# Transformer decoder layer with three attention blocks, feed-forward and routed experts

A Trainium2 kernel in raw Bass, and a series of changes to it. Each change is traced through the code, then its result is given.

`steps()` sorts the stages of all eight batches by a due time into one list, `STEPS`, and the printed tensor, vector and scalar engine loops walk that list in order. Projections land in a ring of `RO` = 2 PSUM banks. The tensor engine raises `out_full` once per slot of `OUT`, the vector engine drains the slot and raises `out_free`, and `out_slot` keeps the tensor engine at most two slots ahead. Cross and self scores use four score banks, and the first block's scores and all probability transposes use two `pt` banks; `score_full` and `pt_full` mark them filled. SBUF buffers such as `QTa`, `keysT`, `x2T` and `OTc` hold one, two or four batches in turn, and explicit waits, counted through tables such as `OUT` and `SCORED`, keep a writer behind the earlier readers.

## The inputs

The reference program's inputs, by name, type and shape:

~~~text
x: float32 [8, 112, 256]
ctx_1024: float32 [8, 375, 256]
mask_Bx1x1xS2_ff0: float32 [8, 1, 1, 375]
L0_attn_W1: float32 [256, 256]
L0_attn_b1: float32 [256]
L0_attn_W2: float32 [256, 256]
L0_attn_b2: float32 [256]
L0_attn_W3: float32 [256, 256]
L0_attn_b3: float32 [256]
L0_attn_W4: float32 [256, 256]
L0_attn_b4: float32 [256]
L0_xattn_cq_w: float32 [256, 256]
L0_xattn_cq_b: float32 [256]
L0_xattn_ck_w: float32 [256, 256]
L0_xattn_ck_b: float32 [256]
L0_xattn_cv_w: float32 [256, 256]
L0_xattn_cv_b: float32 [256]
L0_xattn_co_w: float32 [256, 256]
L0_xattn_co_b: float32 [256]
L0_xattn_co_g: float32 [256]
L0_xattn_co_be: float32 [256]
L0_xattn_sq_w: float32 [256, 256]
L0_xattn_sq_b: float32 [256]
L0_xattn_sk_w: float32 [256, 256]
L0_xattn_sk_b: float32 [256]
L0_xattn_sv_w: float32 [256, 256]
L0_xattn_sv_b: float32 [256]
L0_xattn_so_w: float32 [256, 256]
L0_xattn_so_b: float32 [256]
L0_xattn_so_g: float32 [256]
L0_xattn_so_be: float32 [256]
L0_xattn_fi_w: float32 [256, 1024]
L0_xattn_fi_b: float32 [1024]
L0_xattn_fo_w: float32 [1024, 256]
L0_xattn_fo_b: float32 [256]
L0_xattn_fo_g: float32 [256]
L0_xattn_fo_be: float32 [256]
L0_ffn_centroids: float32 [8, 256]
L0_ffn_gamma: float32 [8, 256]
L0_ffn_beta: float32 [8, 256]
L0_ffn_W1: float32 [8, 1024, 256]
L0_ffn_b1: float32 [8, 1024]
L0_ffn_W2: float32 [8, 256, 1024]
L0_ffn_b2: float32 [8, 256]
~~~

## The kernel

This version passes the check below. Parts that the changes do not touch are left out, as marked.

~~~python
import numpy as np
import concourse.bass as bass
from concourse import mybir
from contextlib import ExitStack, nullcontext
F32 = mybir.dt.float32
I32 = mybir.dt.int32
U32 = mybir.dt.uint32
ALU = mybir.AluOpType
ACT = mybir.ActivationFunctionType
AX = mybir.AxisListType
B, S, D, KX = 8, 112, 256, 375
H, HD = 16, 16
F, E = 1024, 8
C = D // 128
FC = F // 128
FEED = [((0, 1), 34.09), ((2, 3), 39.15), ((4, 5), 45.43), ((6,), 49.62), ((7,), 52.39)]
FN = max(len(batches) for batches, _ in FEED) * S
KP, KC = 125, 3
HG = 4
NG = H // HG
GROUPS = B * NG
HB = 128 // HD
VW = 3 * D // 2
EXTRA = (B * S - 1) // 128
TILES = E + EXTRA
XW = D + 4
ALPHA, TOKEN, MEAN, RSTD = range(D, XW)
NR = 6
RS, RP, RO = 4, 2, 2
EPS = 1e-5
FAR = 4096.0
RT = 4
ROUNDS = FC // RS
COLS = dict(b1=0, b2=2, b3=4, cqb=6, ckb=8, cvb=10, sqb=12, skb=14, svb=16, fib=18, cog=26, cobe=28,
            sog=30, sobe=32, gamma=34, beta=50, moeb1=66, cent=130)
NCOLS = 146
ROWS = ["b4", "cob", "cog", "cobe", "sob", "sog", "sobe", "fob", "fog", "fobe"]
WEIGHTS = ["W1", "W2", "W3", "W4", "cq", "ck", "cv", "co", "sq", "sk", "sv", "so"]
FIRST_START = (0.04, 0.04, 2, 2.72, 7.08, 8.99, 14.85, 18.96)
FIRST = {"aqk": -9.03, "av": -7.45, "as": -7.93, "at": -6.87, "apv": -5.86, "ay": -4.85, "ab": -3.9, "ax": -2.83}
CONTEXT_START = (-1.96, 4.6, 8.05, 13.28, 15.83, 20.93, 23.52, 28.12)
CONTEXT = {"ck": (-1.7, -1.7), "cv": (-1.7, -1.7, -1.7)}
CROSS = {"cq": (-1.54,), "cy": (6.2,), "cb": (7.2,),
         "cx": (8.5,)}
CROSS_GROUP = {"cn": (0.6,), "ct": (1.0, 1.0, 1.03)}
CROSS_HALF = (3.4, 5.4)
SCORES = -0.3
HEADS = (-0.18, -0.04, 0.0, 0.0)
SELF_START = (11.0, 15.0, 19.0, 23.0, 27.0, 31.0, 35.0, 38.95)
SELF_PACE = (1.0, 1.11, 1.0, 1.0, 1.0, 1.0, 1.0, 0.94)
SELF = {"sqk": (0.28,), "sv": (3.48,), "sy": (8.2,),
        "sb": (9.0,), "sx": (10.0,)}
SELF_GROUP = {"ss": 2.01, "sn": 2.6, "st": 3.08}
SELF_HALF = (5.1, 7.1)
FEED_STAGES = {"f1": 0.48, "f2": 1.7, "zf": 2.59, "zb": 3.99, "zn": 4.65, "zx": 4.74, "sc": 5.75, "rk": 6.76}
SEND = (40.92, 41.81, 45.97, 47.66, 55.71, 55.45, 56.62, 58.26)
def steps():
    due = []
    for u in range(B):
        due += [(FIRST_START[u] + lag, stage, u) for stage, lag in FIRST.items()]
        due += [(CONTEXT_START[u] + lag, stage, len(lags) * u + n) for stage, lags in CONTEXT.items() for n, lag in enumerate(lags)]
        due += [(NG * u + lag, stage, len(lags) * u + n) for stage, lags in CROSS.items() for n, lag in enumerate(lags)]
        due += [(SELF_START[u] + lag - (lag > NG and NG * (1 - SELF_PACE[u])), stage, len(lags) * u + n)
                for stage, lags in SELF.items() for n, lag in enumerate(lags)]
        due += [(SELF_START[u] + g * SELF_PACE[u] + lag, stage, u * NG + g) for stage, lag in SELF_GROUP.items() for g in range(NG)]
        due += [(NG * u + lag, "cpv", u * C + m) for m, lag in enumerate(CROSS_HALF)]
        due += [(SELF_START[u] + lag * SELF_PACE[u], "spv", u * C + m) for m, lag in enumerate(SELF_HALF)]
    for n in range(GROUPS):
        due.append((n + SCORES, "cs", n))
        due += [(n + lag, "cm", n * HG + j) for j, lag in enumerate(HEADS)]
        due += [(n + lag, stage, len(lags) * n + k) for stage, lags in CROSS_GROUP.items() for k, lag in enumerate(lags)]
    for q, (batches, start) in enumerate(FEED):
        due += [(start + FEED_STAGES["f1"], "f1", q * ROUNDS + h) for h in range(ROUNDS)]
        due += [(start + j + lag, stage, u) for j, u in enumerate(batches) for stage, lag in FEED_STAGES.items() if stage != "f1"]
    due += [(start, "al", u) for u, start in enumerate(SEND)]
    return [(stage, i) for _, stage, i in sorted(due, key=lambda d: d[0])]
STEPS = steps()
def number(increments):
    count, before = 0, {}
    for stage in STEPS:
        if stage[0] in increments:
            before[stage] = count
            count += increments[stage[0]]
    return before, count
OUT, N_OUT = number(dict(aqk=2, av=1, apv=1, ay=1, ax=1, ck=1, cv=1, cq=1, cpv=1, cy=1, cx=1,
                         sqk=2, sv=1, spv=1, sy=1, sx=1, f2=1, zx=1, sc=1, rk=1))
PT, _ = number({"as": 1, "at": 1, "ct": 1, "st": 1})
COPIED, _ = number({"at": 1, "ct": 1, "st": 1})
ROUND, _ = number({"cs": 1, "ss": 1, "f1": 1})
SCORED, _ = number({"cs": 1, "ss": 1, "f1": RS})
OPENED, N_NORM = number(dict(ay=1, cy=1, sy=1, f2=1, zf=1))
FINISHED, _ = number(dict(ab=1, cb=1, sb=1, zf=1, zb=1))
FINISHES = dict(ay="ab", cy="cb", sy="sb", f2="zf", zf="zb")
PROBS, _ = number({"as": 1, "cm": 1, "ss": HG})
NEGMAX, _ = number({"as": 1, "ss": 1})
NORMED, _ = number({"at": 1})
RECIPS, _ = number({"cn": 1, "sn": 1})
SCALED, _ = number({"cn": HG, "sn": HG})
RESID, _ = number(dict(ab=1, cb=1, sb=1))
HIDDEN, _ = number({"f1": RS})
KEPT, _ = number({"cq": 1})
def decoder_layer(nc, xT, xrow, ctxT, mask, weights, fi, fo, cols, rows, b2rows, moe, x_slots, x_more, out):
    ctx = ExitStack()
    with ctx:
        def sb(name, shape, dt=F32):
            return ctx.enter_context(nc.sbuf_tensor(name, shape, dt))
        def sem(name):
            return ctx.enter_context(nc.semaphore(name))
        MOE_WORDS = E * 2 * C * F
        ARENA = 48834
        arena = sb("arena", [128, ARENA])
        top = [0]
        def take(words):
            top[0] += words
            assert top[0] <= ARENA, top
            return arena[:, top[0] - words:top[0]]
        def ring(words, shape, n=2):
            names, sizes = shape
            return take(n * words).rearrange(f"p (r {' '.join(names)}) -> p r {' '.join(names)}", r=n, **dict(zip(names, sizes)))
# ... lines 120 to 156 left out
        R = {name: spread[0:S, i] for i, name in enumerate(ROWS)}
        W = {name: (wA, wC, wS)[i // 4][:, i % 4] for i, name in enumerate(WEIGHTS)}
# ... lines 159 to 162 left out
        def take_late(words):
            late[0] += words
            assert late[0] <= ARENA
            return arena[:, late[0] - words:late[0]]
# ... lines 167 to 218 left out
        scores = ctx.enter_context(nc.psum_tensor("bank_scores", [128, RS * 512], F32))
        score_bank = [scores[:, b * 512:(b + 1) * 512] for b in range(RS)]
        pt_bank = [ctx.enter_context(nc.psum_tensor(f"bank_pt{i}", [128, 512], F32)) for i in range(RP)]
        out_bank = [ctx.enter_context(nc.psum_tensor(f"bank_out{i}", [128, 512], F32)) for i in range(RO)]
        bank = [*score_bank, *pt_bank, *out_bank]
        def col(name, i=0, p=128):
            return consts[0:p, COLS[name] + i:COLS[name] + i + 1]
# ... lines 226 to 247 left out
        def pt_read(n):
            stage = stage_of_pt[n]
            return (probs_ready, PROBS[stage] + 1) if stage[0] == "as" else (pt_free, COPIED[stage] + 1)
        stage_of_round = {ROUND[stage]: stage for stage in ROUND}
        def bank_read(n, b):
            stage = stage_of_round[n]
            if stage[0] == "cs":
                return scores_masked, stage[1] * HG + b + 1
            if stage[0] == "ss":
                return probs_ready, PROBS[stage] + b + 1
            return hidden_ready, HIDDEN[stage] + b + 1
        def all_probs(kind, n):
            return PROBS["cm", n * HG + HG - 1] + 1 if kind == "c" else PROBS["ss", n] + HG
        def group(n):
            u, g = divmod(n, NG)
            return u, g, g // 2, g % 2
        def further_tiles(engine, experts=True):
            engine.wait_ge(more_placed, 3)
            loaded = [engine.value_load(tile_expert[0:1, c:c + 1], min_val=0, max_val=E - 1)
                      for c in (*range(EXTRA if experts else 0), EXTRA)]
            return loaded[-1], loaded[:-1]
        def when_used(engine, used, j):
            return engine.If(used > j - E) if j >= E else nullcontext()
        @block.sync
        def _(sp):
            sp.dma_start(xT_sb[:, 0:1], xT[:, 0:1]).then_inc(x_first_in, 16)
            sp.dma_start(wA[:, 0:1], weights[:, 0:1]).then_inc(w_first, 16)
            sp.dma_start(wA[:, 1:2], weights[:, 1:2]).then_inc(w_second, 16)
            sp.dma_start(consts[:, :], cols).then_inc(consts_in, 16)
            sp.dma_start(xT_sb[:, 1:4], xT[:, 1:4]).then_inc(x_early_in, 16)
            sp.dma_start(wA[:, 2:4], weights[:, 2:4]).then_inc(w_third, 16)
            sp.dma_start(resid[0:S], xrow).then_inc(xrow_in, 16)
            for u in range(B):
                if u >= 2:
                    sp.wait_ge(out_full, 1 + max(OUT["ck", C * (u - 1) - 1], OUT["cv", KC * (u - 1) - 1]))
                sp.dma_start(context[:, u % 2], ctxT[u]).then_inc(ctx_in[u % 2], 16)
                if u >= 2:
                    sp.wait_ge(scores_masked, H * (u - 1))
                sp.dma_start(masks[0:S, u % 2], mask[u:u + 1].to_broadcast([S, KX])).then_inc(mask_in[u % 2], 16)
                if u == 0:
                    sp.dma_start(xT_sb[:, 4:8], xT[:, 4:8]).then_inc(x_late_in, 16)
                if u == 1:
                    sp.wait_ge(setup, 18)
# ... lines 291 to 293 left out
                if u == B - 2:
                    sp.wait_ge(out_free, OUT["ax", B - 1] + 1)
                    sp.dma_start(moe_w[:, 0], moe[0]).then_inc(moe_in[0], 16)
            sp.wait_ge(out_free, OUT["cy", B - 1] + 1)
            for e in range(1, 5):
                sp.dma_start(moe_w[:, e], moe[e]).then_inc(moe_in[e], 16)
            sp.wait_ge(out_free, OUT["sy", B - 1] + 1)
            for e in range(5, E):
                sp.dma_start(moe_w[:, e], moe[e]).then_inc(moe_in[e], 16)
            sp.wait_ge(hidden_ready, FC * len(FEED))
            sp.dma_start(b2_sb.rearrange("p e d -> p (e d)"), b2rows.to_broadcast([128, E * D])).then_inc(moe_b2_in, 16)
            sp.wait_ge(out_free, N_OUT)
            sp.wait_ge(scattered, 16 * B)
            used = None
# ... lines 308 to 317 left out
        def _(pe):
            mm = nc.tensor.matmul
            def out_slot(n):
                if n >= RO:
                    pe.wait_ge(out_free, n - RO + 1)
                return out_bank[n % RO]
            def score_slot(n, b):
                if n:
                    pe.wait_ge(*bank_read(n - 1, b))
                return score_bank[b]
            def pt_slot(n):
                if n >= RP:
                    pe.wait_ge(*pt_read(n - RP))
                return pt_bank[n % RP]
            def project_T(slot, w, src):
                dst = out_slot(slot)
                for m in range(C):
                    for k in range(C):
                        last = mm(dst[:, m * S:(m + 1) * S], w[:, k, m * 128:(m + 1) * 128], src[:, k], start=k == 0, stop=k == C - 1)
                last.then_inc(out_full, 1)
            def project_keys(slot, m, src):
                dst = out_slot(slot)
                for k in range(C):
                    last = mm(dst[:, 0:KX], W["ck"][:, k, m * 128:(m + 1) * 128], src[:, k], start=k == 0, stop=k == C - 1)
                last.then_inc(out_full, 1)
            def project_rows(slot, src, w, rows=S):
                dst = out_slot(slot)
                for k in range(C):
                    last = mm(dst[0:rows, 0:D], src[:, k], w[:, k], start=k == 0, stop=k == C - 1)
                last.then_inc(out_full, 1)
            def transposed_rows(slot, src):
                dst = out_slot(slot)
                for m in range(C):
                    last = nc.tensor.transpose(dst[:, m * S:(m + 1) * S], src[:, m * 128:(m + 1) * 128], ident[0:S, 0:S])
                last.then_inc(out_full, 1)
            pe.wait_ge(setup, 1)
            for stage, i in STEPS:
                kind, slot = stage[0], OUT.get((stage, i))
                if stage == "aqk":
                    if i == 0:
                        pe.wait_ge(w_first, 16)
                    pe.wait_ge(x_first_in if i == 0 else x_early_in if i < 4 else x_late_in, 16)
                    for q, w in enumerate(("W1", "W2")):
                        if i == 0 and q == 1:
                            pe.wait_ge(w_second, 16)
                        project_T(slot + q, W[w], xT_sb[:, i])
                elif stage == "av":
                    if i == 0:
                        pe.wait_ge(w_third, 16)
                    pe.wait_ge(x_first_in if i == 0 else x_early_in if i < 4 else x_late_in, 16)
                    project_rows(slot, xT_sb[:, i], W["W3"])
                elif stage == "as":
                    pe.wait_ge(out_free, OUT["aqk", i] + 2)
                    dst = pt_slot(PT[stage, i])
                    for k in range(C):
                        last = mm(dst[0:S, 0:S], QTa[:, i % 2, k], KTa[:, i % 2, k], start=k == 0, stop=k == C - 1)
                    last.then_inc(pt_full, 1)
                elif stage == "at":
                    dst = pt_slot(PT[stage, i])
                    pe.wait_ge(probs_normed, NORMED[stage, i] + 1)
                    nc.tensor.transpose(dst[0:S, 0:S], probsA[0:S, i % 2], ident[0:S, 0:S]).then_inc(pt_full, 1)
                elif stage == "apv":
                    dst = out_slot(slot)
                    pe.wait_ge(pt_free, COPIED["at", i] + 1)
                    pe.wait_ge(out_free, OUT["av", i] + 1)
                    for m in range(C):
                        last = mm(dst[:, m * S:(m + 1) * S], va[0:S, i % 4, m * 128:(m + 1) * 128], probsTA[0:S, i % 2],
                                  start=True, stop=True)
                    last.then_inc(out_full, 1)
                elif stage in ("ay", "cy", "sy"):
                    of, src = {"a": (("apv", i), OTa), "c": (("cpv", C * i + 1), OTc), "s": (("spv", C * i + 1), OTs)}[kind]
                    pe.wait_ge(out_free, OUT[of] + 1)
                    project_rows(slot, src[:, i % 2 if kind == "a" else 0], W[{"a": "W4", "c": "co", "s": "so"}[kind]])
                elif stage in ("ax", "cx", "sx", "zx"):
                    opened = {"a": "ay", "c": "cy", "s": "sy", "z": "zf"}[kind]
                    pe.wait_ge(norm_done, FINISHED[FINISHES[opened], i] + 1)
                    transposed_rows(slot, x1[0:S, i] if kind in "az" else ybuf[0:S, OPENED[opened, i] % NR])
                elif stage == "ck":
                    u, m = divmod(i, C)
                    if u == 0:
                        pe.wait_ge(w_cross, 16)
                    pe.wait_ge(ctx_in[u % 2], 16 * (u // 2 + 1))
                    project_keys(slot, m, context[:, u % 2])
                elif stage == "cv":
                    u, c = divmod(i, KC)
                    if u == 0:
                        pe.wait_ge(w_cross, 16)
                    pe.wait_ge(ctx_in[u % 2], 16 * (u // 2 + 1))
                    project_rows(slot, context[:, u % 2, :, c * KP:(c + 1) * KP], W["cv"], KP)
                elif stage == "cq":
                    pe.wait_ge(out_free, OUT["ax", i] + 1)
                    project_T(slot, W["cq"], x1T[:, i % 4])
                elif stage == "sqk":
                    if i == 0:
                        pe.wait_ge(w_self, 16)
                    pe.wait_ge(out_free, OUT["cx", i] + 1)
                    for q, w in enumerate(("sq", "sk")):
                        project_T(slot + q, W[w], x2T[:, i % 2])
                elif stage == "sv":
                    if i == 0:
                        pe.wait_ge(w_self, 16)
                    pe.wait_ge(out_free, OUT["cx", i] + 1)
                    project_rows(slot, x2T[:, i % 2], W["sv"])
                elif stage == "cs":
                    u, g, m, p = group(i)
                    pe.wait_ge(out_free, OUT["cq", u] + 1)
                    pe.wait_ge(out_free, OUT["ck", C * u + C - 1] + 1)
                    score_slot(ROUND[stage, i], HG - 1)
                    for j in range(HG):
                        at = slice(32 * j, 32 * j + 32)
                        last = mm(score_bank[j][0:S, 0:KX], qzC[at, u % 2, m, p], keysT[at, u % 2, m], start=True, stop=True)
                    last.then_inc(score_full, 1)
                elif stage == "ss":
                    u, g, m, p = group(i)
                    pe.wait_ge(out_free, OUT["sqk", u] + 2)
                    score_slot(ROUND[stage, i], HG - 1)
                    for j in range(HG):
                        at = slice(32 * j, 32 * j + 32)
                        last = mm(score_bank[j][0:S, 0:S], qzS[at, u % 2, m, p], KTs[at, u % 2, m], start=True, stop=True)
                    last.then_inc(score_full, 1)
                elif stage in ("ct", "st"):
                    kc, kp, probs = (KC, KP, probsC) if kind == "c" else (1, S, probsS)
# ... lines 440 to 443 left out
                    for j in range(HG):
                        last = nc.tensor.transpose(dst[0:kp, j * S:(j + 1) * S],
                                                   probs[0:S, (n % 2) * HG + j, c * kp:(c + 1) * kp], ident[0:S, 0:S])
                    last.then_inc(pt_full, 1)
                elif stage in ("cpv", "spv"):
                    u, m = divmod(i, C)
                    kc, kp, probsT = (KC, KP, probsTC) if kind == "c" else (1, S, probsTS)
                    dst = out_slot(slot)
                    pe.wait_ge(pt_free, COPIED[kind + "t", kc * (NG * u + 2 * m + 1) + kc - 1] + 1)
                    pe.wait_ge(out_free, OUT["cv", KC * u + KC - 1] + 1 if kind == "c" else OUT["sv", u] + 1)
                    for p in range(2):
                        for c in range(kc):
                            for j in range(HG):
                                v = values[0:kp, u % 2, c] if kind == "c" else vrows[0:kp, u % 2]
                                at = ((m * HG + j) * 3 + p) * HD
                                last = mm(dst[32 * j:32 * j + 32, 0:S], v[:, at:at + 32],
                                          probsT[0:kp, (NG * u + 2 * m + p) % RT, c, j * S:(j + 1) * S],
                                          start=p == 0 and c == 0, stop=p == 1 and c == kc - 1)
                    last.then_inc(out_full, 1)
                elif stage == "f1":
                    q, h = divmod(i, ROUNDS)
                    batches = FEED[q][0]
                    if h == 0:
                        if q == 0:
                            pe.wait_ge(w_ffn, 32)
                        pe.wait_ge(out_free, OUT["sx", batches[-1]] + 1)
                    n = len(batches) * S
                    for b in range(RS):
                        f = h * RS + b
                        dst = score_slot(ROUND[stage, i], b)
                        for k in range(C):
                            last = mm(dst[:, 0:n], fi_sb[:, k, f * 128:(f + 1) * 128], x3T[:, k, batches[0] * S:batches[0] * S + n],
                                      start=k == 0, stop=k == C - 1)
                        last.then_inc(score_full, 1)
                elif stage == "f2":
                    q = next(q for q, (batches, _) in enumerate(FEED) if i in batches)
# ... lines 480 to 482 left out
                    for f in range(FC):
                        last = mm(dst[0:S, 0:D], hiddenT[:, q % 2, f, j * S:(j + 1) * S], fo_sb[:, f], start=f == 0, stop=f == FC - 1)
                    last.then_inc(out_full, 1)
                elif stage == "sc":
                    pe.wait_ge(out_free, OUT["zx", i] + 1)
                    dst = out_slot(slot)
                    for k in range(C):
                        last = mm(dst[0:S, 0:E], x5T[:, i % 2, k], consts[:, COLS["cent"] + k * E:COLS["cent"] + (k + 1) * E],
                                  start=k == 0, stop=k == C - 1)
                    last.then_inc(out_full, 1)
                elif stage == "rk":
                    pe.wait_ge(picked, i + 1)
                    dst = out_slot(slot)
                    if i:
                        mm(dst[0:S, 0:E], ones[:, 0:S], chosen[0:S, i - 1], start=True, stop=False)
                    mm(dst[0:S, 0:E], lower[:, :], onehot[0:S, i], start=i == 0, stop=True).then_inc(out_full, 1)
            pe.wait_ge(out_free, N_OUT)
            mm(bank[7][:, 0:E], ones[:, :], chosen[0:S, B - 1], start=True, stop=True).then_inc(totals, 1)
            expert, used = list(range(E)), None
# ... lines 502 to 547 left out
        def _(dve):
            v = nc.vector
            chain = [0]
            def link(ins):
                chain[0] += 1
                ins.then_inc(dve_chain, 1)
            def linked():
                dve.wait_ge(dve_chain, chain[0])
# ... lines 556 to 558 left out
            v.reduce_sum(qmask[:, :], qhead[:, :].rearrange("p (r h) -> p h r", h=2), axis=AX.X).then_inc(setup_dve, 1)
            dve.wait_ge(setup_dve, 2)
            v.tensor_scalar(qmask[:, :], qmask[:, :], 1.0 / HD ** 0.5, None, ALU.mult).then_inc(setup_dve, 1)
            dve.wait_ge(setup_dve, 3)
            dve.wait_ge(setup, 6)
            dve.wait_ge(consts_in, 16)
            def full(n):
                dve.wait_ge(out_full, n + 1)
                return out_bank[n % RO]
            def been_used(stage, i):
                if i >= 0:
                    dve.wait_ge(out_full, OUT[stage, i] + 1)
            def by_pair(v):
                return v.rearrange("p (a x d) -> p a x d", x=3, d=HD)[:, :, 0::2]
            def open_norm(stage, i):
                k = OPENED[stage, i]
                if k >= NR:
                    was, wi = next(s for s, n in OPENED.items() if n == k - NR)
                    dve.wait_ge(norm_done, FINISHED[FINISHES[was], wi] + 1)
                    if was in ("cy", "sy"):
                        dve.wait_ge(out_full, OUT[was[0] + "x", wi] + 1)
                        dve.wait_ge(resid_ready, B + RESID[was[0] + "b", wi] + 1)
                return k
            def take_stats(k):
                v.bn_stats(stats[0:S, k % NR], ybuf[0:S, k % NR]).then_inc(dve_chain, 1)
                chain[0] += 1
                linked()
                v.bn_aggr(meanvar[0:S, k % NR], stats[0:S, k % NR]).then_inc(stats_ready, 1)
            for stage, i in STEPS:
                kind, slot = stage[0], OUT.get((stage, i))
                if stage == "aqk":
                    if i >= 2:
                        dve.wait_ge(pt_full, PT["as", i - 2] + 1)
                    src = full(slot)
                    for m in range(C):
                        last = v.tensor_scalar(QTa[:, i % 2, m], src[:, m * S:(m + 1) * S], col("b1", m), 1.0 / D ** 0.5, ALU.add, ALU.mult)
                    last.then_inc(out_free, 1)
                    src = full(slot + 1)
                    for m in range(C):
                        last = v.tensor_scalar(KTa[:, i % 2, m], src[:, m * S:(m + 1) * S], col("b2", m), None, ALU.add)
                    last.then_inc(out_free, 1)
                elif stage in ("cq", "sqk"):
                    if i >= 2:
                        scored = "cs" if kind == "c" else "ss"
                        dve.wait_ge(score_full, SCORED[scored, NG * (i - 1) - 1] + 1)
                    qz, bias = (qzC, "cqb") if kind == "c" else (qzS, "sqb")
                    src = full(slot)
                    for m in range(C):
                        for p in range(2):
                            last = v.tensor_scalar(qz[:, i % 2, m, p], src[:, m * S:(m + 1) * S], col(bias, m), qmask[:, p:p + 1],
                                                   ALU.add, ALU.mult)
                    last.then_inc(out_free, 1)
                    if kind == "s":
                        src = full(slot + 1)
                        for m in range(C):
                            last = v.tensor_scalar(KTs[:, i % 2, m], src[:, m * S:(m + 1) * S], col("skb", m), None, ALU.add)
                        last.then_inc(out_free, 1)
                elif stage in ("av", "sv"):
                    if kind == "a":
                        been_used("apv", i - 4)
                    else:
                        been_used("spv", C * (i - 1) - 1)
                    src = full(slot)
                    if kind == "a":
                        v.tensor_copy(va[0:S, i % 4], src[0:S, 0:D]).then_inc(out_free, 1)
                    else:
                        v.tensor_copy(by_pair(vrows[0:S, i % 2]), src[0:S, 0:D].rearrange("p (a h d) -> p a h d", h=2, d=HD)).then_inc(out_free, 1)
                elif stage == "as":
                    n = PT[stage, i]
                    dve.wait_ge(pt_full, n + 1)
                    v.tensor_reduce(negmax["a"][0:S, i], pt_bank[n % RP][0:S, 0:S], AX.X, ALU.max, negate=True)\
                        .then_inc(negmax_ready, 1)
                elif stage == "at":
                    dve.wait_ge(probs_ready, PROBS["as", i] + 1)
                    link(v.reciprocal(recips["a"][0:S, i], sums["a"][0:S, i]))
                    linked()
                    v.tensor_scalar(probsA[0:S, i % 2], probsA[0:S, i % 2], recips["a"][0:S, i], None, ALU.mult)\
                        .then_inc(probs_normed, 1)
                elif stage == "apv":
                    been_used("ay", i - 2)
                    src = full(slot)
                    v.tensor_scalar(OTa[:, i % 2, 0], src[:, 0:S], col("b3", 0), None, ALU.add)
                    v.tensor_scalar(OTa[:, i % 2, 1], src[:, S:2 * S], col("b3", 1), None, ALU.add).then_inc(out_free, 1)
                elif stage in ("cpv", "spv"):
                    u, m = divmod(i, C)
                    dst, bias = {"c": (OTc, "cvb"), "s": (OTs, "svb")}[kind]
                    been_used(kind + "y", u - 1)
                    v.tensor_scalar(dst[:, 0, m], full(slot)[:, 0:S], col(bias, m), None, ALU.add).then_inc(out_free, 1)
                elif stage in ("cn", "sn"):
                    u, g = divmod(i, NG)
                    dve.wait_ge(probs_ready, all_probs(kind, i))
                    v.reciprocal(recips[kind][0:S, u, g * HG:(g + 1) * HG], sums[kind][0:S, u, g * HG:(g + 1) * HG]).then_inc(recips_ready, 1)
                elif stage in ("ay", "cy", "sy", "f2"):
                    k = open_norm(stage, i)
                    src = full(slot)
                    made = {"ay": lambda: i, "cy": lambda: B + RESID["ab", i], "sy": lambda: B + RESID["cb", i],
# ... lines 655 to 657 left out
                    dve.wait_ge(out_free, slot + 1)
                    take_stats(k)
                elif stage in ("ab", "cb", "sb", "zb"):
                    k = OPENED[{"a": "ay", "c": "cy", "s": "sy", "z": "zf"}[kind], i]
                    dve.wait_ge(rstd_ready, k + 1)
                    dst = x1[0:S, i] if kind in "az" else ybuf[0:S, k % NR]
                    v.tensor_scalar(dst, ybuf[0:S, k % NR], meanvar[0:S, k % NR, 0:1], rstd[0:S, k % NR], ALU.subtract, ALU.mult)\
                        .then_inc(norm_done, 1)
                elif stage in ("ax", "zx"):
                    if kind == "a":
                        been_used("cq", i - 4)
                    else:
                        been_used("sc", i - 2)
                    src = full(slot)
                    dst = x1T[:, i % 4] if kind == "a" else x5T[:, i % 2]
                    v.tensor_copy(dst, src[:, 0:2 * S].rearrange("p (c s) -> p c s", c=C)).then_inc(out_free, 1)
                elif stage in ("cx", "sx"):
                    if kind == "c" and i >= 2:
                        been_used("sqk", i - 2)
                        dve.wait_ge(out_full, OUT["sqk", i - 2] + 2)
                        been_used("sv", i - 2)
                    src = full(slot)
                    gain, shift = ("cog", "cobe") if kind == "c" else ("sog", "sobe")
                    for c in range(C):
                        dst = x2T[:, i % 2, c] if kind == "c" else x3T[:, c, i * S:(i + 1) * S]
                        last = v.tensor_scalar(dst, src[:, c * S:(c + 1) * S], col(gain, c), col(shift, c), ALU.mult, ALU.add)
                    last.then_inc(out_free, 1)
                elif stage == "ck":
                    u, m = divmod(i, C)
                    if u >= 2:
                        dve.wait_ge(score_full, SCORED["cs", NG * (u - 1) - 1] + 1)
                    v.tensor_scalar(keysT[:, u % 2, m], full(slot)[:, 0:KX], col("ckb", m), None, ALU.add).then_inc(out_free, 1)
                elif stage == "cv":
                    u, c = divmod(i, KC)
                    been_used("cpv", C * (u - 1) - 1)
                    v.tensor_copy(by_pair(values[0:KP, u % 2, c]), full(slot)[0:KP, 0:D].rearrange("p (a h d) -> p a h d", h=2, d=HD))\
                        .then_inc(out_free, 1)
                elif stage == "cm":
                    n, j = divmod(i, HG)
                    u, g, m, p = group(n)
                    at = g * HG + j
                    if at == 0:
                        dve.wait_ge(mask_in[u % 2], 16 * (u // 2 + 1))
                    if j == 0 and n >= 2:
                        dve.wait_ge(pt_full, PT["ct", KC * (n - 1) - 1] + 1)
                    dve.wait_ge(score_full, SCORED["cs", n] + 1)
                    v.tensor_tensor_reduce(out=probsC[0:S, i % (2 * HG)], in0=score_bank[j][0:S, 0:KX], in1=masks[0:S, u % 2],
                                           scale=-1.0, scalar=3.0e38, op0=ALU.add, op1=ALU.min,
                                           accum_out=negmax["c"][0:S, u, at:at + 1]).then_inc(scores_masked, 1)
                elif stage == "ss":
                    u, g, m, p = group(i)
                    dve.wait_ge(score_full, SCORED[stage, i] + 1)
                    v.tensor_reduce(negmax["s"][0:S, u, g * HG:(g + 1) * HG],
                                    scores[0:S].rearrange("p (j s) -> p j s", j=HG)[:, :, 0:S], AX.X, ALU.max,
                                    negate=True).then_inc(negmax_ready, 1)
                elif stage == "zf":
# ... lines 714 to 718 left out
                    linked()
                    dve.wait_ge(x1_biased, KEPT["cq", i] + 1)
                    v.scalar_tensor_tensor(ybuf[0:S, k % NR], ybuf[0:S, kf % NR], rstd[0:S, kf % NR], x1[0:S, i],
                                           ALU.mult, ALU.add).then_inc(norm_done, 1)
# ... lines 723 to 754 left out
                elif stage == "rk":
# ... lines 756 to 764 left out
                    v.tensor_scalar(token_slot[0:S, i:i + 1], slotf[0:S, i:i + 1], spare[0:S, 0, i:i + 1], None, ALU.min).then_inc(placed, 1)
            dve.wait_ge(out_free, N_OUT)
            def place_rest():
                ec = [0]
                def elink(ins):
                    ec[0] += 1
                    ins.then_inc(e_chain, 1)
                    dve.wait_ge(e_chain, ec[0])
# ... lines 773 to 794 left out
            def normalise_tile(j):
                dve.wait_ge(tile_in[j % 4], 16 * (j // 4 + 1))
                x = xs[:, j % 4]
                if j >= 2:
                    dve.wait_ge(t_xT_full, j - 1)
                v.tensor_scalar(xsn[:, j % 2], x[:, 0:D], x[:, MEAN:MEAN + 1], x[:, RSTD:RSTD + 1], ALU.subtract, ALU.mult)\
                    .then_inc(t_normed, 1)
                v.tensor_copy(tile_token[:, j:j + 1], x[:, TOKEN:TOKEN + 1])
# ... lines 803 to 831 left out
            def finish_tile(j):
                dve.wait_ge(t_rstd, j + 1)
                if j >= 2:
                    dve.wait_ge(y_sent[j % 2], 16 * (j // 2))
                v.tensor_scalar(ys[:, j % 2], yrow[:, j % 2], meanvar[:, j % NR, 0:1], rstd[:, j % NR], ALU.subtract, ALU.mult)\
                    .then_inc(t_y_ready, 1)
# ... lines 838 to 850 left out
        def _(act):
            a = nc.scalar
            act.wait_ge(w_first, 16)
            act.dma_start(R["b4"], rows[:, 0:D].to_broadcast([S, D])).then_inc(b4_in, 16)
            act.dma_start(wC, weights[:, 4:8]).then_inc(w_cross, 16)
            act.dma_start(spread[0:S, 1:].rearrange("p r d -> p (r d)"), rows[:, D:].to_broadcast([S, (len(ROWS) - 1) * D]))\
                .then_inc(rows_in, 16)
            act.dma_start(wS, weights[:, 8:12]).then_inc(w_self, 16)
            act.dma_start(fi_sb, fi).then_inc(w_ffn, 16)
            act.dma_start(fo_sb, fo).then_inc(w_ffn, 16)
            act.wait_ge(consts_in, 16)
            for stage, i in STEPS:
                kind = stage[0]
                if stage == "as":
                    if i >= 2:
                        act.wait_ge(pt_full, PT["at", i - 2] + 1)
                    act.wait_ge(negmax_ready, NEGMAX[stage, i] + 1)
                    a.activation(probsA[0:S, i % 2], pt_bank[PT[stage, i] % RP][0:S, 0:S], ACT.Exp,
                                 bias=negmax["a"][0:S, i], accum_out=sums["a"][0:S, i]).then_inc(probs_ready, 1)
                elif stage == "at":
                    if i >= 2:
                        act.wait_ge(out_full, OUT["apv", i - 2] + 1)
                    act.wait_ge(pt_full, PT[stage, i] + 1)
                    a.activation(probsTA[0:S, i % 2], pt_bank[PT[stage, i] % RP][0:S, 0:S], ACT.Copy).then_inc(pt_free, 1)
                elif stage == "cm":
                    u, at = divmod(i, H)
# ... lines 877 to 879 left out
                elif stage == "ss":
                    u, g, m, h = group(i)
                    if i >= 2:
                        act.wait_ge(pt_full, PT["st", i - 2] + 1)
                    act.wait_ge(negmax_ready, NEGMAX[stage, i] + 1)
                    for j in range(HG):
# ... lines 886 to 961 left out
            def inverse_deviation(k, rows, stats_sem, ready_sem, n, eps=0):
                pool.wait_ge(stats_sem, n + 1)
                g.tensor_tensor(vareps[0:rows, k % NR], meanvar[0:rows, k % NR, 1:2], scal[0:rows, eps:eps + 1], ALU.add).then_inc(vareps_ready, 1)
                vareps_count[0] += 1
                pool.wait_ge(vareps_ready, vareps_count[0])
                g.tensor_tensor(rstd[0:rows, k % NR], vareps[0:rows, k % NR], scal[0:rows, 1:2], ALU.pow).then_inc(ready_sem, 1)
# ... lines 968 to 1037 left out
def kernel(**inputs):
# ... lines 1039 to 1042 left out
    def chunks(w):
        return w.reshape(-1, 128, w.shape[-1]).transpose(1, 0, 2)
    def columns(v):
        return v.reshape(-1, 128).T
# ... lines 1047 to 1071 left out
    ap = {n: nc.dram_tensor(n, v.shape, mybir.dt.from_np(v.dtype), kind="ExternalInput").ap() for n, v in arrays.items()}
    x_slots = nc.dram_tensor("x_slots", ((E + B) * 128, XW), F32, kind="Internal").ap()
    x_more = nc.dram_tensor("x_more", ((EXTRA + B) * 128, XW), F32, kind="Internal").ap()
    out = nc.dram_tensor("out", (B * S + 256, D), F32, kind="ExternalOutput").ap()
# ... lines 1076 to 1079 left out
~~~

## The check

Each version is built for the chip and then run in the instruction-level simulator with its race detector on. The run must end, and the outputs must be finite and agree with the reference within bounds. A version can fail by a data race (a PSUM bank conflict among them), a semaphore race, a deadlock, NaN or inf, wrong values, a read of memory that it has not written, or a refusal by the build. The simulator fills memory that was never written with NaN and refuses most reads of bytes that still belong to an earlier tile.

## Change 1, to the kernel above

~~~diff
--- before.py
+++ after.py
@@ -364,7 +364,6 @@
                 elif stage == "av":
                     if i == 0:
                         pe.wait_ge(w_third, 16)
-                    pe.wait_ge(x_first_in if i == 0 else x_early_in if i < 4 else x_late_in, 16)
                     project_rows(slot, xT_sb[:, i], W["W3"])
                 elif stage == "as":
                     pe.wait_ge(out_free, OUT["aqk", i] + 2)
@@ -394,14 +393,12 @@
                     transposed_rows(slot, x1[0:S, i] if kind in "az" else ybuf[0:S, OPENED[opened, i] % NR])
                 elif stage == "ck":
                     u, m = divmod(i, C)
-                    if u == 0:
+                    if i == 0:
                         pe.wait_ge(w_cross, 16)
                     pe.wait_ge(ctx_in[u % 2], 16 * (u // 2 + 1))
                     project_keys(slot, m, context[:, u % 2])
                 elif stage == "cv":
                     u, c = divmod(i, KC)
-                    if u == 0:
-                        pe.wait_ge(w_cross, 16)
                     pe.wait_ge(ctx_in[u % 2], 16 * (u // 2 + 1))
                     project_rows(slot, context[:, u % 2, :, c * KP:(c + 1) * KP], W["cv"], KP)
                 elif stage == "cq":
@@ -414,9 +411,6 @@
                     for q, w in enumerate(("sq", "sk")):
                         project_T(slot + q, W[w], x2T[:, i % 2])
                 elif stage == "sv":
-                    if i == 0:
-                        pe.wait_ge(w_self, 16)
-                    pe.wait_ge(out_free, OUT["cx", i] + 1)
                     project_rows(slot, x2T[:, i % 2], W["sv"])
                 elif stage == "cs":
                     u, g, m, p = group(i)
@@ -565,9 +559,6 @@
             def full(n):
                 dve.wait_ge(out_full, n + 1)
                 return out_bank[n % RO]
-            def been_used(stage, i):
-                if i >= 0:
-                    dve.wait_ge(out_full, OUT[stage, i] + 1)
             def by_pair(v):
                 return v.rearrange("p (a x d) -> p a x d", x=3, d=HD)[:, :, 0::2]
             def open_norm(stage, i):
@@ -587,8 +578,6 @@
             for stage, i in STEPS:
                 kind, slot = stage[0], OUT.get((stage, i))
                 if stage == "aqk":
-                    if i >= 2:
-                        dve.wait_ge(pt_full, PT["as", i - 2] + 1)
                     src = full(slot)
                     for m in range(C):
                         last = v.tensor_scalar(QTa[:, i % 2, m], src[:, m * S:(m + 1) * S], col("b1", m), 1.0 / D ** 0.5, ALU.add, ALU.mult)
@@ -614,10 +603,6 @@
                             last = v.tensor_scalar(KTs[:, i % 2, m], src[:, m * S:(m + 1) * S], col("skb", m), None, ALU.add)
                         last.then_inc(out_free, 1)
                 elif stage in ("av", "sv"):
-                    if kind == "a":
-                        been_used("apv", i - 4)
-                    else:
-                        been_used("spv", C * (i - 1) - 1)
                     src = full(slot)
                     if kind == "a":
                         v.tensor_copy(va[0:S, i % 4], src[0:S, 0:D]).then_inc(out_free, 1)
@@ -635,14 +620,12 @@
                     v.tensor_scalar(probsA[0:S, i % 2], probsA[0:S, i % 2], recips["a"][0:S, i], None, ALU.mult)\
                         .then_inc(probs_normed, 1)
                 elif stage == "apv":
-                    been_used("ay", i - 2)
                     src = full(slot)
                     v.tensor_scalar(OTa[:, i % 2, 0], src[:, 0:S], col("b3", 0), None, ALU.add)
                     v.tensor_scalar(OTa[:, i % 2, 1], src[:, S:2 * S], col("b3", 1), None, ALU.add).then_inc(out_free, 1)
                 elif stage in ("cpv", "spv"):
                     u, m = divmod(i, C)
                     dst, bias = {"c": (OTc, "cvb"), "s": (OTs, "svb")}[kind]
-                    been_used(kind + "y", u - 1)
                     v.tensor_scalar(dst[:, 0, m], full(slot)[:, 0:S], col(bias, m), None, ALU.add).then_inc(out_free, 1)
                 elif stage in ("cn", "sn"):
                     u, g = divmod(i, NG)
@@ -664,18 +647,10 @@
                     v.tensor_scalar(dst, ybuf[0:S, k % NR], meanvar[0:S, k % NR, 0:1], rstd[0:S, k % NR], ALU.subtract, ALU.mult)\
                         .then_inc(norm_done, 1)
                 elif stage in ("ax", "zx"):
-                    if kind == "a":
-                        been_used("cq", i - 4)
-                    else:
-                        been_used("sc", i - 2)
                     src = full(slot)
                     dst = x1T[:, i % 4] if kind == "a" else x5T[:, i % 2]
                     v.tensor_copy(dst, src[:, 0:2 * S].rearrange("p (c s) -> p c s", c=C)).then_inc(out_free, 1)
                 elif stage in ("cx", "sx"):
-                    if kind == "c" and i >= 2:
-                        been_used("sqk", i - 2)
-                        dve.wait_ge(out_full, OUT["sqk", i - 2] + 2)
-                        been_used("sv", i - 2)
                     src = full(slot)
                     gain, shift = ("cog", "cobe") if kind == "c" else ("sog", "sobe")
                     for c in range(C):
@@ -684,12 +659,9 @@
                     last.then_inc(out_free, 1)
                 elif stage == "ck":
                     u, m = divmod(i, C)
-                    if u >= 2:
-                        dve.wait_ge(score_full, SCORED["cs", NG * (u - 1) - 1] + 1)
                     v.tensor_scalar(keysT[:, u % 2, m], full(slot)[:, 0:KX], col("ckb", m), None, ALU.add).then_inc(out_free, 1)
                 elif stage == "cv":
                     u, c = divmod(i, KC)
-                    been_used("cpv", C * (u - 1) - 1)
                     v.tensor_copy(by_pair(values[0:KP, u % 2, c]), full(slot)[0:KP, 0:D].rearrange("p (a h d) -> p a h d", h=2, d=HD))\
                         .then_inc(out_free, 1)
                 elif stage == "cm":
~~~

The change drops several tensor-engine waits on loads and on `out_free`, and removes the vector engine's `been_used` waits, its `pt_full` wait at `aqk`, its `score_full` wait at `ck` and its direct `out_full` wait at `cx`. Two things are to be checked: whether `OTc` and `OTs` are overwritten only after `cy` and `sy` of the previous batch have read them, and whether `QTa`, `KTa` and `keysT` are overwritten only after their score matmuls finish.

`OTc` and `OTs` are written after `full(slot)`, which waits for `out_full` to reach `slot + 1`. The tensor engine raises `out_full` slot by slot in `STEPS` order. `cy` of batch u-1 stands at 4u + 2.2 and `cpv` of batch u at 4u + 3.4. `sy` against the next `spv` gives 19.2 and 20.66, 23.64 and 24.1, then gaps of 0.9, and 43.2 and 43.74. The Trainium skill, page "TensorE: Matmul & The Clock Gate", has matmuls complete in program order, so a full `cpv` slot means the earlier `cy` or `sy` has read.

`as` i-2 reads `QTa` and `KTa` at -7.89 before `aqk` 2 at -7.03 and `aqk` 3 at -6.31; later gaps are wider. The last `cs` of batch u-2 stands at 4u - 5.3, and the closest `ck` is 21.82 against 18.7. The same `full(slot)` covers these buffers, and the others whose waits go. For `values`, the last `cpv` of batch u-2 against `cv` of batch u is closest at 21.4 and 21.82. For `OTa`, `ay` i-2 against `apv` i is closest at -4.81 and -3.86. For `x2T`, `sv` i-2 stands at 4i + 6.48 and `cx` i at 4i + 8.5. The gaps for `va`, `vrows`, `x1T` and `x5T` are all above 3.

The dropped tensor waits repeat earlier ones: `av` follows `aqk`, `sv` follows `sqk`, and `cv` 0 follows `ck` 0, which keeps its `w_cross` wait.

Verdict: it passes the check.

Result: the version passed the check.

## Change 2, on top of change 1

~~~diff
--- before.py
+++ after.py
@@ -40,8 +40,8 @@
 FIRST = {"aqk": -9.03, "av": -7.45, "as": -7.93, "at": -6.87, "apv": -5.86, "ay": -4.85, "ab": -3.9, "ax": -2.83}
 CONTEXT_START = (-1.96, 4.6, 8.05, 13.28, 15.83, 20.93, 23.52, 28.12)
 CONTEXT = {"ck": (-1.7, -1.7), "cv": (-1.7, -1.7, -1.7)}
-CROSS = {"cq": (-1.54,), "cy": (6.2,), "cb": (7.2,),
-         "cx": (8.5,)}
+CROSS = {"cq": (-1.54,), "cy": (8.39,), "cb": (9.26,),
+         "cx": (10.77,)}
 CROSS_GROUP = {"cn": (0.6,), "ct": (1.0, 1.0, 1.03)}
 CROSS_HALF = (3.4, 5.4)
 SCORES = -0.3
@@ -626,6 +626,8 @@
                 elif stage in ("cpv", "spv"):
                     u, m = divmod(i, C)
                     dst, bias = {"c": (OTc, "cvb"), "s": (OTs, "svb")}[kind]
+                    if u:
+                        dve.wait_ge(out_full, OUT[kind + "y", u - 1] + 1)
                     v.tensor_scalar(dst[:, 0, m], full(slot)[:, 0:S], col(bias, m), None, ALU.add).then_inc(out_free, 1)
                 elif stage in ("cn", "sn"):
                     u, g = divmod(i, NG)
~~~

The change moves `cy`, `cb` and `cx` later in `STEPS` and makes the vector engine wait on `out_full` for the previous batch's `cy` or `sy` before writing `OTc` or `OTs`. Two things are to be checked: whether the tensor engine can reach that `cy` without vector work queued behind the waiting `cpv`, and whether `OTc` holds both halves of one batch until `cy` reads them.

`cpv` for half 0 of batch 1 stands at 4 + 3.4 = 7.4, and `cy` of batch 0 at 8.39. Before that `cy` come 39 slots of the `FIRST` stages, 15 of `ck` and `cv`, 3 of `cq` and 3 of `cpv`, so it has slot 60. The vector engine, at that `cpv`, waits for `out_full` to reach 61.

Between the two stands `at` of batch 6, at 14.85 - 6.87 = 7.98. There the tensor engine meets `pe.wait_ge(probs_normed, NORMED[stage, i] + 1)`, a wait for 7, and batches 0 to 5 have given 6. The seventh increment belongs to the vector engine's own `at` step, queued behind the waiting `cpv`. Matmuls start in program order by the Trainium skill, page "TensorE: Matmul & The Clock Gate", so `cy` cannot pass `at`. The vector engine waits for `cy`, `cy` for `at`, and `at` for the vector engine.

`OTc` got batch 0's halves at 3.4 and 5.4, and the wait does keep them intact, but `cy` never arrives to read them.

Verdict: it deadlocks.

Result: the version deadlocked.

~~~text
DeadlockException: Deadlock detected!
simulate(): machine quiescent with 23 timeline(s) still parked — deadlock:
  core 0 I-4148: parked on SemWait { wait: SyncWait { sync_type: semaphore, id: 123, ant_name: Some("out_full"), wait_mode: sem_ge_imm, wait_value: Some(61), wait_reg: None }, receive_overhead_ns: 11 }
  core 0 I-6366: parked on DeviceAcquire { device: Engine { engine: Activation, component: WAIT_STAGE }, role: OTHER, parts: DeviceParts { mask: 65535, mode: 0 } }
  core 0 I-6366: parked on SemWait { wait: SyncWait { sync_type: semaphore, id: 128, ant_name: Some("scores_masked"), wait_mode: sem_ge_imm, wait_value: Some(33), wait_reg: None }, receive_overhead_ns: 8 }
  core 0 I-6368: parked on DeviceAcquire { device: Engine { engine: Activation, component: WAIT_STAGE }, role: OTHER, parts: DeviceParts { mask: 65535, mode: 0 } }
[cut]
~~~

## Change 3, on top of change 1

~~~diff
--- before.py
+++ after.py
@@ -40,8 +40,8 @@
 FIRST = {"aqk": -9.03, "av": -7.45, "as": -7.93, "at": -6.87, "apv": -5.86, "ay": -4.85, "ab": -3.9, "ax": -2.83}
 CONTEXT_START = (-1.96, 4.6, 8.05, 13.28, 15.83, 20.93, 23.52, 28.12)
 CONTEXT = {"ck": (-1.7, -1.7), "cv": (-1.7, -1.7, -1.7)}
-CROSS = {"cq": (-1.54,), "cy": (6.2,), "cb": (7.2,),
-         "cx": (8.5,)}
+CROSS = {"cq": (-1.54,), "cy": (8.39,), "cb": (9.26,),
+         "cx": (10.77,)}
 CROSS_GROUP = {"cn": (0.6,), "ct": (1.0, 1.0, 1.03)}
 CROSS_HALF = (3.4, 5.4)
 SCORES = -0.3
~~~

The change gives `cy`, `cb` and `cx` larger lags in `CROSS`, so that the three stages stand later in `STEPS`, and adds no wait. Two things are to be checked: whether `cy` of each batch has read `OTc` before `cpv` of the next batch writes it, and whether `cx` fills each `x2T` slot after its earlier readers and ahead of its own `sqk` and `sv`.

`OTc` has a single copy: `cpv` writes `dst[:, 0, m]` and `cy` reads index 0. Half 0 of batch u is due at 4u + 3.4, half 1 at 4u + 5.4, and `cy` of batch u-1 now at 4u + 4.39. The vector engine's only wait there is `full(slot)` for its own `cpv`. For u = 1 the write is queued at 7.4. The tensor engine then meets `at` of batch 6 at 7.98 and needs `probs_normed` 7, which the vector engine gives in a step behind that write. The Trainium skill, page "PSUM — Partial Sum Buffer", calls the VectorE queue strict FIFO, so the write comes first. `cy` of batch 0, at 8.39, reads half 0 of batch 1 together with half 1 of batch 0.

`cx` i stands at 4i + 10.77. The earlier reader `sv` i-2 is done by 14.48 against 18.77 for i = 2 and 34.48 against 38.77 for i = 7, and its own `sqk` follows at 11.28 against 10.77 and 39.23 against 38.77. That slot holds.

The mixed read is ordered by semaphores, so it yields no race but a wrong cross-attention row block.

Verdict: it gives wrong values.

Result: the version gave wrong values.

~~~text
output 0 (8, 112, 256): relative error 3.140e-01 (under 2e-2 is asked for); farthest at (4, 79, 182): 0.13904251158237457 for 2.0266363620758057
~~~

## Change 4, on top of change 1

~~~diff
--- before.py
+++ after.py
@@ -626,6 +626,8 @@
                 elif stage in ("cpv", "spv"):
                     u, m = divmod(i, C)
                     dst, bias = {"c": (OTc, "cvb"), "s": (OTs, "svb")}[kind]
+                    if u:
+                        dve.wait_ge(out_full, OUT[kind + "y", u - 1] + 1)
                     v.tensor_scalar(dst[:, 0, m], full(slot)[:, 0:S], col(bias, m), None, ALU.add).then_inc(out_free, 1)
                 elif stage in ("cn", "sn"):
                     u, g = divmod(i, NG)
~~~

The change makes the vector engine, at `cpv` and `spv` of every batch but the first, wait on `out_full` for the previous batch's `cy` or `sy` before writing `OTc` or `OTs`. Two things are to be checked: whether `cy` of batch `u - 1` precedes `cpv` of batch `u` in `STEPS`, and whether `sy` likewise precedes `spv` for every `SELF_START` and `SELF_PACE`.

`cy` of batch u-1 is due at 4(u-1) + 6.2 = 4u + 2.2, and the two `cpv` steps of batch u at 4u + 3.4 and 4u + 5.4. `OUT["cy", u - 1]` is thus a smaller slot than either `cpv`. The vector engine itself drains that `cy` slot earlier in its loop through `src = full(slot)`, a wait for the same `out_full` value. `out_full` only counts up, so the added wait is already met when it is reached, and the tensor engine needs nothing queued behind it.

For `sy`, the term `NG * (1 - SELF_PACE[u])` is taken from lag 8.2, while `spv` has lag 5.1 times the pace. The pairs for batches 1 to 7 are 19.2 and 20.661, 23.64 and 24.1, 27.2 and 28.1, 31.2 and 32.1, 35.2 and 36.1, 39.2 and 40.1, 43.2 and 43.744. `sy` is first in each, the tightest being 0.46 where batch 1 has pace 1.11. The vector engine has again passed the same count in its `sy` step.

Batch 0 is exempt through `if u:`, so no index falls below zero and no added wait can park.

Verdict: it passes the check.

Result: the version passed the check.
